# A change to a kernel

A Trainium2 kernel in raw Bass. Each change is traced through the code before it is run; then its result is given, and at the end why.

## The inputs

From the reference program:

~~~python
kernel_name = 'mk_gps_d1_gnn_r8_c3a2b9'
~~~

The reference program's inputs, by name, type and shape:

~~~text
x: float32 [384, 1024]
src: int32 [6144]
dst: int32 [6144]
edge_type_5: int32 [6144]
L0_gnn_edge_type_weights: float32 [4]
L0_gnn_wq: float32 [1024, 1024]
L0_gnn_bq: float32 [1024]
L0_gnn_wk: float32 [1024, 1024]
L0_gnn_bk: float32 [1024]
L0_gnn_wv: float32 [1024, 1024]
L0_gnn_bv: float32 [1024]
L0_gnn_wiq: float32 [1024, 1024]
L0_gnn_biq: float32 [1024]
L0_gnn_wik: float32 [1024, 1024]
L0_gnn_bik: float32 [1024]
L0_gnn_wiv: float32 [1024, 1024]
L0_gnn_biv: float32 [1024]
L0_gnn_wo: float32 [1024, 1024]
L0_gnn_bo: float32 [1024]
L0_mix_Wq: float32 [1024, 1024]
L0_mix_Wk: float32 [1024, 1024]
L0_mix_Wv: float32 [1024, 1024]
L0_mix_Wo: float32 [1024, 1024]
L0_mix_Wf: float32 [256, 64]
L0_ffn_Wr: float32 [1024, 8]
L0_ffn_br: float32 [8]
L0_ffn_W1: float32 [8, 1024, 2048]
L0_ffn_b1: float32 [8, 2048]
L0_ffn_W2: float32 [8, 2048, 1024]
L0_ffn_b2: float32 [8, 1024]
~~~

## The kernel

This version passes the check below. Parts that the changes do not touch are left out, as marked.

~~~python
from contextlib import ExitStack
import concourse.bass as bass
from concourse import mybir
F32 = mybir.dt.float32
F32R = mybir.dt.float32r
BF16 = mybir.dt.bfloat16
I32 = mybir.dt.int32
U32 = mybir.dt.uint32
ALU = mybir.AluOpType
ACT = mybir.ActivationFunctionType
AX = mybir.AxisListType
P = 128
N = 384
NT = N // P
DM = 1024
KT = DM // P
H = 16
HD = DM // H
FD = 256
E = 6144
EB = 3
ET = E // P // EB
NE = 8
DF = 2048
FT = DF // P
SLOTS = P
ROUNDS = -(-N // SLOTS)
MORE = 1 + (ROUNDS - 1) * NE
EPS = 1e-5
NEG = -1e30
SCALE = HD ** -0.5
PIECE = KT * P
UNIT = 2 * PIECE
RAW = 4
TURN = 2 * RAW
SPLIT = 4
AHEAD = 3
BANKS = 4
TURNS = 11
C = N
LAYER_PIECES = TURNS * TURN
PAIRS = TURN
T_V, V2, T_Q, Q2, T_K, K2, OUT = (PAIRS + 2 * TURN + i * TURN for i in range(7))
WIDE = {k for first, count in ((0, 4), (V2, 4), (OUT, 8)) for k in range(first, first + 2 * count, 2)}
EDGE_AT = [T_V + 6, T_V + 7, *range(V2, T_Q, 2), *range(T_Q, T_K + 2)]
EDGE_SLOT = {k: s for s, k in enumerate(EDGE_AT)}
UNITS = 16
F_TURNS = UNITS // RAW
F_PIECES = 2 * UNITS
FIRST2 = 4
MIX_AT = FIRST2 + 1
WO = OUT + TURN
UP = 3
EDGE_STEPS = 26
MASK_STEPS = 14
PRE = 4
def build(nc, x, edges, etw, bias, wall, wf, wr, br, wffn, bffn, yrows, out):
    rows = yrows
    y_dram = nc.dram_tensor("y_rows", (NE * C, DM), F32, kind="Internal").ap()
    b_dram = nc.dram_tensor("b_dram", (3, NE * 3 * KT, P), BF16, kind="Internal").ap()
    with ExitStack() as ctx:
        def sb(name, shape, dt=F32):
            return ctx.enter_context(nc.sbuf_tensor(name, shape, dt))
        def sem(name):
            return ctx.enter_context(nc.semaphore(name))
        bank = [ctx.enter_context(nc.psum_tensor(f"bank{i}", [P, 512], F32)) for i in range(2 * BANKS)]
        raw = sb("raw", [P, RAW, UNIT])
# ... lines 68 to 110 left out
        hi_ring = [whi[:, i:i + 2, :].rearrange("p a n -> p (a n)") for i in (0, 2)] + [a_all[:, i * UNIT:(i + 1) * UNIT] for i in (0, 1)]
        lo_ring = [wlo[:, i:i + 2, :].rearrange("p a n -> p (a n)") for i in (0, 2)] + [m[:, 2 * UNIT:3 * UNIT] for m in (a_all, t_all)]
# ... lines 113 to 163 left out
        raw_in = [sem(f"raw_in{i}") for i in range(RAW)]
        consts = sem("consts")
        hi_done = sem("hi_done")
        lo_done = sem("lo_done")
# ... lines 168 to 284 left out
        def gp_bank(name, i):
            return bank[BANKS + gp[name, i] % BANKS]
        def gp_take(eng, name, i):
            n = gp[name, i] - BANKS
            if n >= 0:
                eng.wait_ge(gp_act if gp_by[n] == "act" else gp_dve, gp_by[:n + 1].count(gp_by[n]))
        def gp_wait(eng, name, i):
            eng.wait_ge(gp_full, gp[name, i] + 1)
# ... lines 293 to 295 left out
        proj_bank = [bank[3], bank[7]]
        starts = [k for k in range(LAYER_PIECES) if k - 1 not in WIDE]
        fill_start = {h: K2 + FIRST2 + h for h in range(KT - FIRST2)}
        fill_start.update({MIX_AT + 3 * j: OUT + 2 * j for j in range(4)})
        fill_start[H + 1] = WO
        def width(k):
            return 2 if k in WIDE else 1
        def ahead(k):
            before = starts[starts.index(k) - 1] if k else 0
            return [n for n in starts if before < n + width(n) - SPLIT <= k]
        def part(k):
            return raw[:, (k // 2) % RAW, (k % 2) * PIECE:(k % 2 + width(k)) * PIECE]
        def ring(m, k):
            return m[:, k % SPLIT:k % SPLIT + width(k), :].rearrange("p a n -> p (a n)")
        def take(eng, n):
            j = n - (K2 - V2 + 2 * NT)
            if j >= 0:
                if j >= 2:
                    eng.wait_ge(evicted, 4 * KT + j - 1)
            elif n in (0, 1):
                eng.wait_ge(qk_lo, 2 * KT - 1 + n)
            elif n in (2, 3):
                eng.wait_ge(gp_dve, gp_by[:gp["feat", 4 * H - 6 + n] + 1].count("dve"))
            elif n == 6:
                eng.wait_ge(mix_done, H)
            elif n == 7:
                eng.wait_ge(mix_done, H)
            elif n - 4 < KT:
                eng.wait_ge(evicted, n - 4 + 1)
            elif n - 4 < KT + 2 * NT:
                eng.wait_ge(v2_done, n - 4 - KT + 1)
            else:
                eng.wait_ge(evicted, n - 4 - 2 * NT + 1)
        def ring_bank(n):
            j = n - (K2 - V2 + 2 * NT)
            if j >= 0:
                return proj_bank[j % 2]
            return bank[2 + n] if n < 4 else bank[(2 + n) % 4]
        def feature(h, i):
            g, part_ = i % 2, i // 2
            b = gp_bank("feat", 4 * h + i)
            if h % 2:
                return qf[g][:, part_, :], b[:, 0:N]
            if part_ == 0:
                return kf[g][:, 0:2, :], b[:, :].rearrange("p (t f) -> p t f", t=2)
            return kf[g][:, 2, :], b[:, 0:FD]
        def kv_bank(g):
            return bank[0][:, 2 * P * (g % 2):2 * P * (g % 2) + 2 * (HD + 1)]
        block = ctx.enter_context(nc.Block())
        @block.sync
        def _(sp):
            for t in range(NT):
                sp.dma_start(x_tok[:, t, :], x[t]).then_inc(in_x[t], 16)
            def fetch(n):
                sp.wait_ge(lo_done, 2 * n + 2)
                dst = raw[:, n % RAW, :]
                quarter = dst.rearrange("p (j n) -> p j n", j=4)
                k = 2 * n
                if k < PAIRS or V2 <= k < T_Q:
                    first, m = (8, n) if k < PAIRS else (32, n - V2 // 2)
                    for i in range(2):
                        src = wall[first + m // 2 * 2 + i].rearrange("p (f h n) -> p f h n", f=2, h=2)
                        sp.dma_start(quarter[:, 2 * i:2 * i + 2, :], src[:, :, m % 2, :]).then_inc(raw_in[n % RAW], 16)
                elif k < T_V:
                    c = n - PAIRS // 2
                    for i in range(2):
                        sp.dma_start(dst[:, i * PIECE:(i + 1) * PIECE],
                                     wall[4 * i + c // 2][:, c % 2 * PIECE:(c % 2 + 1) * PIECE]).then_inc(raw_in[n % RAW], 16)
                elif k < OUT:
                    first = 28 if k < V2 else 12 + (k - T_Q) // TURN * 4
                    sp.dma_start(dst, wall[first + n % 4]).then_inc(raw_in[n % RAW], 32)
                else:
                    m = n - OUT // 2
                    o = m % 2
                    src = wall[36 + o * 4:40 + o * 4].rearrange("j p (w h n) -> p j w h n", w=2, h=2)
                    sp.dma_start(quarter, src[:, :, 1 - m // 4, m // 2 % 2, :]).then_inc(raw_in[n % RAW], 32)
            fetch(0)
            for dst, src in ((biases[:, :], bias), (wr_sb[:, :, :], wr), (br_sb[:, :], br), (etw_sb[:, :], etw),
                             (wf_sb[0:HD, :], wf), (wf_sb[HD:P, :], wf), (bffn_sb[:, :], bffn.rearrange("p e g -> p (e g)"))):
                sp.dma_start(dst, src).then_inc(in_small, 16)
            sp.wait_ge(consts, 1)
            for n in range(LAYER_PIECES // 2):
                if n:
                    fetch(n)
                z = n - RAW
                if 0 <= z < NE * C // P:
                    sp.dma_start(rows[z * P:(z + 1) * P, :].rearrange("p (a n) -> p a n", a=8),
                                 zero[:, :].rearrange("p (a n) -> p a n", a=1).to_broadcast([P, 8, 128])).then_inc(zeroed, 16)
                elif NE * C // P <= z < NE * C // P + NE:
                    e = z - NE * C // P
                    sp.dma_start(y_dram[e * C + SLOTS:(e + 1) * C, :].rearrange("(p r) (a n) -> p (r a) n", p=P, a=8),
                                 zero[:, :].rearrange("p (a n) -> p a n", a=1).to_broadcast([P, (ROUNDS - 1) * 8, 128])).then_inc(zeroed, 16)
            def unit(g, u, e):
                sp.wait_ge(lo_done, g * F_PIECES + LAYER_PIECES + 2 * u + 2)
                dst = raw[:, u % RAW, :].rearrange("p (j n) -> p j n", j=4)
                if u < 8:
                    for i in range(2):
                        src = wffn[bass.ds(e * UNITS + u // 2 * 2 + i, 1)].rearrange("a p (f h n) -> (a p) f h n", f=2, h=2)
                        sp.dma_start(dst[:, 2 * i:2 * i + 2, :], src[:, :, u % 2, :]).then_inc(raw_in[u % RAW], 16)
                else:
                    src = wffn[bass.ds(e * UNITS + u // 4 * 4, 4)].rearrange("j p (q n) -> p j q n", q=4)
                    sp.dma_start(dst, src[:, :, u % 4, :]).then_inc(raw_in[u % RAW], 32)
            def expert(g, e, e_next, row):
                for u in range(PRE, UNITS):
                    unit(g, u, e)
                    if u == UNITS // 2 and row is not None:
                        sp.wait_ge(x_turned, 2 * g + 2)
                        sp.wait_ge(scattered, 16 * 2 * NT)
                        sp.dma_start(x_slot, rows[bass.ds(row, SLOTS), :]).then_inc(x_in, 16)
                if e_next is not None:
                    for u in range(PRE):
                        unit(g + 1, u, e_next)
            sp.wait_ge(b_out, 32)
            sp.wait_ge(b_zero, 1)
            sp.dma_start(b16[0:3 * NE, :], b_dram.rearrange("n (e g) p -> (n e) (g p)", e=NE)).then_inc(b_in, 16)
            for u in range(PRE):
                unit(0, u, 0)
            with sp.Fori(0, NE - 1) as g:
                expert(g, g, g + 1, (g + 1) * C)
            sp.wait_ge(busy_ready, 4)
            busiest = sp.value_load(extra[0:1, 0:1], min_val=0, max_val=NE - 1)
            more = sp.value_load(over[0:1, 0:1], min_val=0, max_val=1)
            expert(NE - 1, NE - 1, busiest, busiest * C + SLOTS)
            with sp.If(more > 0):
                expert(NE, busiest, 0, SLOTS)
                for r in range(1, ROUNDS):
                    with sp.Fori(0, NE - 1) as e:
                        expert(r * NE + e + 1, e, e + 1, (e + 1) * C + r * SLOTS)
                    if r + 1 < ROUNDS:
                        expert(r * NE + NE, NE - 1, 0, (r + 1) * SLOTS)
                    else:
                        expert(r * NE + NE, NE - 1, busiest, busiest * C + SLOTS)
            expert(more * MORE + NE, busiest, None, None)
            for o in range(2):
                for t in range(NT):
                    sp.wait_ge(fin, NT * o + t + 1)
                    sp.dma_start(out[t][:, o * 512:(o + 1) * 512], x_tok[:, t, o * 512:(o + 1) * 512]).then_inc(stored, 16)
            sp.wait_ge(stored, 16 * 2 * NT)
        @block.gpsimd
        def _(pool):
            pool.memset(zero[:, :], 0.0).then_inc(consts, 1)
            pool.memset(ident[:, :], 0.0).then_inc(consts, 1)
# ... lines 438 to 462 left out
            for n in range(3):
# ... lines 464 to 466 left out
                if n < 2:
                    pool.wait_ge(b_parts, 3 * n + 2)
                    pool.tensor_tensor(b_left, b_left if n else bffn_sb[:, :], b_part[n], ALU.subtract).then_inc(b_parts, 1)
                    pool.wait_ge(b_parts, 3 * n + 3)
            def expert(g, e):
                pool.wait_ge(biased, g + 1)
                pool.tensor_copy(pick[:, :], picks[:, bass.ds(e, 1)].to_broadcast([P, P])).then_inc(pick_ready, 1)
            for h in range(H + 4):
                if h < H:
                    pool.wait_ge(qf_hi, h + 1)
                    pool.tensor_tensor(qf_s[h % 2][:, 1, :, :], qf[h % 2], qf_s[h % 2][:, 0, :, :].bitcast(F32), ALU.subtract).then_inc(qf_lo, 1)
                if h % 2 == 1 and h >= 5:
                    c = (h - 5) // 2
# ... lines 480 to 501 left out
            def split2_lo(c):
                for m in range(2):
                    pool.wait_ge(qk_hi, 2 * KT + 2 * c + m + 1)
                    pool.tensor_tensor(qk2[:, m, 1, :], dense[:, m * KT + c, :], qk2[:, m, 0, :].bitcast(F32), ALU.subtract)\
                        .then_inc(qk_lo, 1)
            def mo_low(kh, n):
                pool.wait_ge(mo_hi, n)
                hi_, lo_ = mo_s[kh]
                pool.tensor_tensor(lo_, moT[:, 4 * kh:4 * kh + 4, :], hi_.bitcast(F32), ALU.subtract).then_inc(mo_lo, 1)
            mo_low(1, 1)
            split2_lo(0)
            for h in range(H + 3):
                if h % 2 == 1 and (h + 1) // 2 < KT:
                    split2_lo((h + 1) // 2)
                if h % 2 == 0 and h >= 4:
                    c = (h - 4) // 2
                    pool.wait_ge(av_hi, c + 1)
                    pool.tensor_tensor(T_lo[:, c, :], norm[:, 1, :], T_hi[:, c, :].bitcast(F32), ALU.subtract).then_inc(av_done, 1)
                if 1 <= h <= H:
                    g = h - 1
                    pool.wait_ge(v_hi, g + 1)
                    pool.tensor_tensor(v_s[:, :, 1, :], v_tok[:, :, g, 0:HD], v_s[:, :, 0, :].bitcast(F32), ALU.subtract).then_inc(v_lo, 1)
                if h == FIRST2:
                    mo_low(0, 2)
# ... lines 526 to 531 left out
            for c in range(2):
                for t in range(NT):
                    pool.indirect_dma_start(out=rows, out_offset=bass.IndirectOffsetOnAxis(ap=posi[:, c, t:t + 1].bitcast(U32), axis=0),
                                            in_=mo_t[:, t, :], in_offset=None).then_inc(scattered, 16)
            pool.wait_ge(busy_ready, 4)
# ... lines 537 to 546 left out
            for t in range(NT):
                for c in range(2):
                    pool.indirect_dma_start(out=yg[2 * t + c], out_offset=None, in_=y_dram,
                                            in_offset=bass.IndirectOffsetOnAxis(ap=posg[:, c, t:t + 1].bitcast(U32), axis=0)).then_inc(got[2 * t + c], 16)
        @block.scalar
        def _(act):
            seq = [0]
            def link(ins):
                seq[0] += 1
                ins.then_inc(act_seq, 1)
                act.wait_ge(act_seq, seq[0])
            def hi(k):
                if k % 2 == 0:
                    act.wait_ge(raw_in[(k // 2) % RAW], (k // TURN + 1) * 32)
                act.wait_ge(used, k + width(k))
                act.activation(ring(whi, k), part(k), ACT.Copy).then_inc(hi_done, width(k))
            def v_out(o):
                for t in range(NT):
                    if t < NT - 1:
                        act.wait_ge(v_full, (NT - 1) * o + t + 1)
                    else:
                        act.wait_ge(used, 4 * o + 4 + SPLIT)
                    act.activation(v_tok[:, t, H // 2 * o:H // 2 * (o + 1), 0:HD],
                                   bank[NT * o + t][:, :].rearrange("p (h d) -> p h d", d=HD), ACT.Copy).then_inc(v_done, 1)
            def qk_high(c, m):
                if c >= 2:
                    act.wait_ge(gp_full, gp["feat", 8 * (c - 2) + 7] + 1)
                act.wait_ge(used, PAIRS + 2 * c + m + 1 + SPLIT)
                act.activation(qk[c % 2][:, m, 0, :], bank[2 + m][:, 0:N], ACT.Copy).then_inc(qk_hi, 1)
            def t_high(first, n, j, b):
                act.wait_ge(used, first + j + 1 + SPLIT)
                act.activation(T_hi[:, j, :], ring_bank(n)[:, 0:N], ACT.Identity,
                               bias=biases[:, b * KT + j:b * KT + j + 1]).then_inc(t_hi_done, 1)
# ... lines 580 to 582 left out
            for i in range(KT):
                gp_wait(act, "xnT", i)
                act.activation(A_hi[:, i, :], gp_bank("xnT", i)[:, 0:N], ACT.Copy).then_inc(hi_copy, 1)
            hi(2)
            act.wait_ge(in_small, 16 * 7)
            act.activation(wf_s[:, 0, :], wf_sb[:, :], ACT.Copy).then_inc(wf_split, 1)
            act.wait_ge(sp_abs, 1)
            link(act.activation(small[:, 40:44], small[:, 36:40], ACT.Exp, scale=-1.0))
# ... lines 591 to 594 left out
            for n in range(3):
                for i in range(2):
                    w = min(P, NE * 3 * KT - i * P)
                    r = 2 * n + i
                    act.activation(b_turn[0:w, n, i, :], bank[3 + r // 4][0:w, r % 4 * P:(r % 4 + 1) * P], ACT.Copy).then_inc(b_copied, 1)
            act.wait_ge(b_copied, 6)
            for i in range(2):
# ... lines 602 to 613 left out
            def kv_high(g):
                own, other = (slice(HD * (p % 2), HD * (p % 2) + HD) for p in (g, g + 1))
                b = kv_bank(g).rearrange("p (f d) -> p f d", f=2)
                act.wait_ge(kv_full, g // 2 * 2 + 2)
                if g >= 2:
                    act.wait_ge(mix_full, g - 1)
                act.activation(kv[g % 2][:, 0, :, own], b[:, :, 0:HD], ACT.Copy)
                act.activation(kv[g % 2][:, 0, :, other], b[:, :, HD:HD + 1].to_broadcast([P, 2, HD]), ACT.Copy).then_inc(kv_hi, 1)
            def features(h):
                if h >= 2 and h % 2 == 0:
                    act.wait_ge(kv_full, h)
                elif h >= 3:
                    act.wait_ge(qf_lo, h - 1)
                for i in range(4):
                    dst, src = feature(h, i)
                    gp_wait(act, "feat", 4 * h + i)
                    act.activation(dst, src, ACT.Relu, scale=-1.0).then_inc(feat_relu, 1)
                    act.wait_ge(feat_relu, 4 * h + i + 1)
                    act.activation(dst, dst, ACT.Exp, scale=-1.0).then_inc(feat_exp, 1)
                if h % 2:
                    act.wait_ge(feat_done, h + 1)
                    if h >= 3:
                        act.wait_ge(mix_full, h - 1)
                    for g in range(2):
                        act.activation(qf_s[g][:, 0, :, :], qf[g], ACT.Copy).then_inc(qf_hi, 1)
            for h in range(H + 2):
                k = PAIRS + 2 + h
# ... lines 641 to 653 left out
            def mo_high(kh):
                act.activation(mo_s[kh][0], moT[:, 4 * kh:4 * kh + 4, :], ACT.Copy).then_inc(mo_hi, 1)
            def split2_hi(c):
                if c >= 1:
                    act.wait_ge(sc_full, NT * 2 * c)
                act.wait_ge(evicted, 4 * KT + c + 1)
                for m in range(2):
                    act.activation(qk2[:, m, 0, :], dense[:, m * KT + c, :], ACT.Copy).then_inc(qk_hi, 1)
            for k in starts:
                if k < PAIRS + 2 + H + 2 or k >= K2 + FIRST2:
                    continue
                for n in ahead(k):
# ... lines 666 to 673 left out
                if k < V2:
                    if k == T_V + 4:
                        act.wait_ge(gp_full, gp["feat", 4 * H - 1] + 1)
                    t_high(T_V, k - T_V, k - T_V, 4)
                elif k < T_Q:
                    o = (k - V2) // 4
                    if (k - V2) % 4 == 2:
                        for t in range(NT):
# ... lines 682 to 687 left out
                            act.activation(v_tok[:, t, H // 2 * o:H // 2 * (o + 1), 0:HD],
                                           ring_bank(KT + NT * o + t)[:, :].rearrange("p (h d) -> p h d", d=HD), ACT.Copy).then_inc(v2_done, 1)
                elif k < Q2:
                    t_high(T_Q, k - V2 + 2 * NT, k - T_Q, 0)
                elif T_K <= k < K2:
                    t_high(T_K, k - V2 + 2 * NT, k - T_K, 2)
            act.wait_ge(biv_ready, 4)
            for h in range(H + 3):
                if 2 <= h < H + 2:
                    g = h - 2
                    act.wait_ge(pt_full, NT * g + NT)
                    act.activation(probT[:, 0, NT - 1, :], pt_bank[NT - 1][:, 0:N], ACT.Copy).then_inc(pt_hi, 1)
                if h % 2 == 1 and (h + 1) // 2 < KT:
                    split2_hi((h + 1) // 2)
                if h == FIRST2:
                    act.wait_ge(used, OUT + SPLIT)
                    mo_high(0)
                for n in ahead(fill_start[h]) if h in fill_start else ():
                    hi(n)
                if h % 2 == 0 and h >= 4:
                    c = (h - 4) // 2
                    act.wait_ge(used, (OUT if c < KT // 2 else OUT + 4) + SPLIT)
                    act.wait_ge(av_sum, 2 * c + 2)
                    act.activation(T_hi[:, c, :], norm[:, 1, :], ACT.Copy).then_inc(av_hi, 1)
                if h < H:
                    for t in range(NT):
                        act.wait_ge(sc_done, NT * h + t + 1)
                        act.activation(prob[h % 2][:, t, :], prob[h % 2][:, t, :], ACT.Exp, scale=-1.0,
                                       bias=small[:, 64 + 16 * (h % 2) + t:65 + 16 * (h % 2) + t],
                                       accum_out=small[:, 68 + 16 * (h % 2) + t:69 + 16 * (h % 2) + t]).then_inc(exp_done, 1)
                if 1 <= h <= H:
                    g = h - 1
                    for t in range(NT - 1):
                        act.wait_ge(pt_full, NT * g + t + 1)
                        act.activation(probT[:, 0, t, :], pt_bank[t][:, 0:N], ACT.Copy).then_inc(pt_hi, 1)
                if 2 <= h < H + 2:
                    g = h - 2
                    act.wait_ge(av_full, g + 1)
                    if g >= 1:
                        act.wait_ge(av_sum, g)
                    act.activation(norm[0:HD, 0, :], av_bank[HD:P, 0:N], ACT.Identity,
                                   bias=biv2[HD:P, g // 2, g % 2:g % 2 + 1]).then_inc(av_left, 1)
                if 1 <= h <= H:
                    act.activation(v_s[:, :, 0, :], v_tok[:, :, h - 1, 0:HD], ACT.Copy).then_inc(v_hi, 1)
                if h < H:
                    act.wait_ge(inv_ready, h + 1)
                    for t in range(1, NT):
                        i = 76 + 16 * (h % 2) + t
                        last = act.activation(prob[h % 2][:, t, :], prob[h % 2][:, t, :], ACT.Copy, scale=small[:, i:i + 1])
                    last.then_inc(prob_act, 1)
            def x2_copy(c):
                act.wait_ge(x2_turned, c + 1)
                act.activation(dense[:, c, :], bank[(0, 1, 3, 7)[c % 4]][:, 0:N], ACT.Copy).then_inc(x2_out, 1)
            def hi_f(g, u):
                act.wait_ge(raw_in[u % RAW], g * F_TURNS * 32 + (TURNS * 32 + (u // RAW + 1) * 32))
                act.wait_ge(used, g * F_PIECES + LAYER_PIECES + SPLIT + 2 * (u - UP))
                act.activation(hi_ring[u % RAW], raw[:, u % RAW, :], ACT.Copy).then_inc(hi_done, 2)
            for k in starts[starts.index(WO) + 1:]:
                for n in ahead(k):
                    hi(n)
            act.wait_ge(used, LAYER_PIECES - 2 + SPLIT)
            hi_f(0, 0)
            for c in range(KT // 2):
                x2_copy(c)
            act.activation(small[:, 156:157], ident[:, 0:1], ACT.Sqrt)
            for c in range(KT // 2, KT):
                x2_copy(c)
            act.wait_ge(var_ready, 2)
            act.activation(small[:, 8:8 + NT], small[:, 4:4 + NT], ACT.Sqrt).then_inc(std_ready, 1)
            act.wait_ge(used, LAYER_PIECES + SPLIT)
            hi_f(0, 1)
            act.wait_ge(nm_ready, 1)
            for t in range(NT):
                act.activation(mo_t[:, t, :], x_tok[:, t, :], ACT.Identity, bias=small[:, 148 + t:149 + t], scale=small[:, t:t + 1]).then_inc(xl_ready, 1)
            hi_f(0, 2)
            def x_high(p):
                for j in range(2):
                    act.wait_ge(x_turned, 2 * p + j + 1)
                    act.activation(xt[:, 4 * j:4 * j + 4, 0, :], bank[6 + j][:, :].rearrange("p (k c) -> p k c", k=4), ACT.Copy).then_inc(x_hi, 1)
            def h_copy(g, b):
                act.wait_ge(used, g * F_PIECES + LAYER_PIECES + SPLIT + 4 * b + 4)
                act.activation(h_row[:, b % 2, :], bank[b % 2][:, :], ACT.Copy).then_inc(h_copied, 1)
            def h_high(g, b):
                act.wait_ge(h_turned, 4 * g + b + 1)
                act.activation(hid[:, 4 * b:4 * b + 4, 0, :], bank[4 + b % 2][:, :].rearrange("p (k c) -> p k c", k=4), ACT.Relu).then_inc(h_hi, 1)
            def y_copy(g, i):
                act.wait_ge(used, g * F_PIECES + LAYER_PIECES + SPLIT + 24 + 8 * i)
                if i == 0:
                    act.wait_ge(y_in, g * 32 + 32)
                act.activation(y_row[:, i * 512:(i + 1) * 512], bank[2 + i][:, :], ACT.Copy).then_inc(y_copied, 1)
            def y_store(g, i, row):
                y_copy(g, i)
                act.wait_ge(y_copied, 2 * g + i + 3)
                act.dma_start(y_dram[bass.ds(row, SLOTS), i * 512:(i + 1) * 512], y_row[:, i * 512:(i + 1) * 512]).then_inc(y_in, 16)
            def expert(g, row):
                for u in range(UNITS):
                    if u in (2, 4, 6, 8):
                        h_copy(g, u // 2 - 1)
                    if u in (3, 5, 7, 9):
                        h_high(g, u // 2 - 1)
                    if row is None and u == 8:
                        act.wait_ge(y_in, g * 32 + 32)
                        act.wait_ge(g_turned, 1)
                        act.activation(backT, bank[6][:, 0:N].rearrange("p (t n) -> p t n", t=NT), ACT.Copy).then_inc(g_out, 1)
                    if u == 12:
                        if row is None:
                            y_copy(g, 0)
                        else:
                            y_store(g, 0, row)
                    if u == 14 and row is not None:
                        x_high(g + 1)
                    if row is not None or u + UP < UNITS:
                        hi_f(g, u + UP)
                if row is None:
                    y_copy(g, 1)
                else:
                    y_store(g, 1, row)
            act.sem_inc(y_copied, 2)
            act.sem_inc(y_in, 32)
            act.wait_ge(zeroed, 16 * (NE * C // P + NE))
            x_high(0)
# ... lines 809 to 822 left out
        def _(pe):
            def piece(k, dst, rhs_hi, rhs_lo, half=None):
                if half != 1:
                    pe.wait_ge(lo_done, k + 1 + TURN)
                w_hi = ring(whi, k).rearrange("p (c o) -> p c o", c=KT)
                w_lo = ring(wlo, k).rearrange("p (c o) -> p c o", c=KT)
                for c in range(KT) if half is None else range(4 * half, 4 * half + 4):
                    pe.matmul(dst, w_hi[:, c, :], rhs_hi[:, c, :], start=(c == 0), stop=False)
                    pe.matmul(dst, w_hi[:, c, :], rhs_lo[:, c, :], start=False, stop=False)
                    last = pe.matmul(dst, w_lo[:, c, :], rhs_hi[:, c, :], start=False, stop=(c == KT - 1))
                if half != 0:
                    last.then_inc(used, 1)
            def wide(k, t, dst, x_hi, x_lo, first, last, chunks=range(4)):
                pe.wait_ge(lo_done, k + 2 + TURN)
                w_hi = ring(whi, k).rearrange("p (j c n) -> p c j n", j=4, c=4)
                w_lo = ring(wlo, k).rearrange("p (j c n) -> p c j n", j=4, c=4)
                out4 = dst[:, :].rearrange("p (j n) -> p j n", j=4)
                tok = slice(t * P, (t + 1) * P)
                for c in chunks:
                    pe.matmul(out4, x_hi[:, c, tok], w_hi[:, c, :, :], start=(first and c == 0), stop=False)
                    pe.matmul(out4, x_hi[:, c, tok], w_lo[:, c, :, :], start=False, stop=False)
                    ins = pe.matmul(out4, x_lo[:, c, tok], w_hi[:, c, :, :], start=False, stop=(last and c == 3))
                return ins
            pe.sem_inc(used, SPLIT)
            pe.sem_inc(biased, 1)
            pe.wait_ge(consts, 6)
            pe.wait_ge(xn_ready, NT)
# ... lines 850 to 889 left out
            def mix(g):
                pe.wait_ge(kv_ready, g + 1)
                if g >= 2:
                    pe.wait_ge(mix_done, g - 1)
                pe.wait_ge(qf_lo, g + 1)
                for n, (kv_part, q_part) in enumerate(((0, 0), (0, 1), (1, 0))):
                    for f in range(2):
                        last = pe.matmul(bank[1 - g % 2][:, 0:N], kv[g % 2][:, kv_part, f, :], qf_s[g % 2][:, q_part, f, :],
                                         start=(n == 0 and f == 0), stop=(n == 2 and f == 1))
                last.then_inc(mix_full, 1)
# ... lines 900 to 1007 left out
            def wo_tile(m, t):
                o, kh = m % 2, m // 2
                ins = wide(WO + 2 * m, t, bank[BANKS * o + t], T_hi[:, 4 * kh:4 * kh + 4], T_lo[:, 4 * kh:4 * kh + 4], kh == 0, kh == 1)
                if t == NT - 1:
                    ins.then_inc(used, 2)
                elif kh == 1:
                    ins.then_inc(x2_full, 1)
# ... lines 1015 to 1066 left out
            def turn_x2(chunks, tiles):
                for c in chunks:
                    b = bank[(0, 1, 3, 7)[c % 4]]
                    if c >= KT // 2 and 0 in tiles:
                        pe.wait_ge(x2_out, c - KT // 2 + 1)
                    for t in tiles:
                        ins = pe.transpose(b[:, t * P:(t + 1) * P], x_tok[:, t, c * P:(c + 1) * P], ident[:, :])
                    if NT - 1 in tiles:
                        ins.then_inc(x2_turned, 1)
            def score(chunks):
                for c in chunks:
                    pe.wait_ge(x2_out, c + 1)
                    for t in range(NT):
                        ins = pe.matmul(bank[2][:, t * NE:(t + 1) * NE], dense[:, c, t * P:(t + 1) * P], wr_sb[:, c, :],
                                        start=False, stop=True, skip_group_check=True)
                return ins
# ... lines 1083 to 1117 left out
            def turn_x(p):
                pe.wait_ge(x_in, 16 * p)
                for j in range(2):
                    for k in range(4):
                        last = pe.transpose(bank[6 + j][:, k * P:(k + 1) * P], x_slot[:, (4 * j + k) * P:(4 * j + k + 1) * P], ident[:, :])
                    last.then_inc(x_turned, 1)
            def turn_h(g, b):
                pe.wait_ge(h_copied, 4 * g + b + 1)
                if b >= 2:
                    pe.wait_ge(h_lo, 4 * g + b - 1)
                for k in range(4):
                    last = pe.transpose(bank[4 + b % 2][:, k * P:(k + 1) * P], h_row[:, b % 2, k * P:(k + 1) * P], ident[:, :])
                last.then_inc(h_turned, 1)
            def bias_row(b, col, final):
                return pe.matmul(bank[b][:, :], pick2 if final else pick[:, :], b16[:, col:col + 512], start=True, stop=False)
            def unit(g, u, b, lhs, final):
                pe.wait_ge(lo_done, g * F_PIECES + LAYER_PIECES + TURN + 2 * u + 2)
                w_hi, w_lo = (m[u % RAW].rearrange("p (j c n) -> p c j n", j=4, c=4) for m in (hi_ring, lo_ring))
                for c in range(4):
                    for n, (x_part, w) in enumerate(((0, w_hi), (0, w_lo), (1, w_hi))):
                        last = pe.matmul(bank[b][:, :].rearrange("p (j n) -> p j n", j=4), lhs[:, c, x_part, :], w[:, c, :, :],
                                         start=False, stop=(final and c == 3 and n == 2))
                last.then_inc(used, 2)
            def combine(g, i):
                pe.wait_ge(y_copied, 2 * g + i + 3)
                for t in range(NT):
                    pe.matmul(bank[(0, 1, 4, 5, 6, 7)[NT * i + t]][:, :], backT[:, t, :], y_row[:, i * 512:(i + 1) * 512],
                              start=True, stop=True).then_inc(comb_full, 1)
            def expert(g, final):
                pe.wait_ge(x_lo, 2 * g + 1)
                if final:
                    pe.wait_ge(pick2_ready, 1)
                else:
                    pe.wait_ge(pick_ready, g + 1)
                if final:
                    pe.wait_ge(g_ready, 1)
                    for t in range(NT):
                        last = pe.transpose(bank[6][:, t * P:(t + 1) * P], back[:, t, :], ident[:, :])
                    last.then_inc(g_turned, 1)
                for b in range(4):
                    bias_row(b % 2, 512 * b, final)
                    unit(g, 2 * b, b % 2, xt[:, 0:4], False)
                    if b == 0:
                        pe.wait_ge(x_lo, 2 * g + 2)
                    if b >= 1:
                        turn_h(g, b - 1)
                    unit(g, 2 * b + 1, b % 2, xt[:, 4:8], True)
                for i in range(2):
                    pe.wait_ge(y_copied, 2 * g + i + 1)
                    ins = bias_row(2 + i, DF + 512 * i, final)
                    if i == 1:
                        ins.then_inc(biased, 1)
                    for q in range(4):
                        if i == 0:
                            pe.wait_ge(h_lo, 4 * g + q + 1)
                        unit(g, 8 + 4 * i + q, 2 + i, hid[:, 4 * q:4 * q + 4], q == 3)
                        if i == 0 and q == 0:
                            turn_h(g, 3)
                        if i == 1 and q == 0 and not final:
                            turn_x(g + 1)
                        if i == 1 and q == 1 and final:
                            pe.wait_ge(g_out, 1)
                            combine(g, 0)
                if final:
                    combine(g, 1)
# ... lines 1183 to 1192 left out
        def _(dve):
            seq = [0]
            def link(ins):
                seq[0] += 1
                ins.then_inc(dve_seq, 1)
                dve.wait_ge(dve_seq, seq[0])
            dve.sem_inc(lo_done, TURN)
            def lo(k):
                dve.wait_ge(hi_done, k + width(k))
                dve.tensor_tensor(ring(wlo, k), part(k), ring(whi, k).bitcast(F32), ALU.subtract).then_inc(lo_done, width(k))
            mv = small[:, 12:12 + 2 * NT].rearrange("p (t a) -> p t a", a=2)
            st = small[:, 96:96 + 12 * NT].rearrange("p (t a b) -> p t a b", a=2, b=6)
# ... lines 1205 to 1224 left out
            for t in range(NT):
                dve.tensor_scalar(mo_t[:, t, :], x_tok[:, t, :], mv[:, t, 0:1], small[:, t:t + 1], ALU.subtract, ALU.mult).then_inc(xn_ready, 1)
            lo(0)
            for i in range(KT):
# ... lines 1229 to 1239 left out
            dve.wait_ge(wf_split, 1)
            dve.tensor_tensor(wf_s[:, 1, :], wf_sb[:, :], wf_s[:, 0, :].bitcast(F32), ALU.subtract).then_inc(wf_split, 1)
            neg, ab, ln = small[:, 32:36], small[:, 36:40], small[:, 44:48]
            link(dve.tensor_scalar(neg, etw_sb[:, :], -1.0, None, ALU.mult))
# ... lines 1244 to 1263 left out
            def qk_low(c, m):
                dve.wait_ge(qk_hi, 2 * c + m + 1)
                dve.tensor_tensor(qk[c % 2][:, m, 1, :], bank[2 + m][:, 0:N], qk[c % 2][:, m, 0, :].bitcast(F32), ALU.subtract).then_inc(qk_lo, 1)
            def t_low(n, j, b):
                dve.wait_ge(t_hi_done, j + 1 + (0 if n < KT else KT if n < Q2 - V2 + 2 * NT else 2 * KT))
                dve.scalar_tensor_tensor(out=T_lo[:, j, :], in0=ring_bank(n)[:, 0:N], scalar=biases[:, b * KT + j:b * KT + j + 1],
                                         in1=T_hi[:, j, :].bitcast(F32), op0=ALU.add, op1=ALU.subtract).then_inc(evicted, 1)
            qk_low(0, 0)
            lo(12)
            qk_low(0, 1)
            def mix_out(g):
                own, other = (slice(HD * (p % 2), HD * (p % 2) + HD) for p in (g, g + 1))
                o = bank[1 - g % 2]
                dve.wait_ge(mix_full, g + 1)
                if g >= 4:
                    dve.wait_ge(mix_norm, (g - 4) // 2 + 1)
                dve.tensor_scalar(norm[own, g // 2 % 2, :], o[other, 0:N], 1e-6, None, ALU.add).then_inc(norm_ready, 1)
                dve.tensor_copy(moT[own, g // 2, :], o[own, 0:N]).then_inc(mix_done, 1)
            def invert(c, half):
                dve.wait_ge(norm_ready, 2 * c + 2)
                n = norm[:, c % 2, half * N // 2:(half + 1) * N // 2]
                dve.reciprocal(n, n).then_inc(norm_inv, 1)
            for h in range(H + 2):
# ... lines 1287 to 1292 left out
                for g in (h - 2, h - 1) if h >= 2 and h % 2 == 0 else ():
# ... lines 1294 to 1297 left out
                    dve.tensor_tensor(kv[g % 2][:, 1, :, other], b[:, :, HD:HD + 1].to_broadcast([P, 2, HD]),
                                      kv[g % 2][:, 0, :, other].bitcast(F32), ALU.subtract).then_inc(kv_ready, 1)
                if k < T_V:
                    qk_low(h // 2 + 1, h % 2)
# ... lines 1302 to 1304 left out
                if h < H:
                    for i in range(4):
                        dst, src = feature(h, i)
                        dve.wait_ge(feat_exp, 4 * h + i + 1)
                        dve.scalar_tensor_tensor(out=dst, in0=src, scalar=0.0, in1=dst, op0=ALU.max, op1=ALU.add).then_inc(gp_dve, 1)
                        if i == 3:
                            dve.wait_ge(gp_dve, gp_by[:gp["feat", 4 * h + i] + 1].count("dve"))
                            dve.sem_inc(feat_done, 1)
                if h >= 3:
                    invert((h - 3) // 2, (h - 3) % 2)
# ... lines 1315 to 1322 left out
            def edge_step(ins):
                steps[0] += 1
                ins.then_inc(edup_done, 1)
                dve.wait_ge(edup_done, steps[0])
            def edge_keys(m):
# ... lines 1328 to 1335 left out
                edge_step(dve.tensor_tensor(ekey, ekey, ed, ALU.add))
                dve.sem_inc(ekey_ready, 1)
                edge_step(dve.tensor_scalar(eval_, ety, 0.0, 4.0, ALU.is_equal, ALU.mult))
                edge_step(dve.tensor_tensor(eval_, eval_, ety, ALU.add))
# ... lines 1340 to 1342 left out
            def evict2(k):
                first, b = (Q2, 1) if k < T_K else (K2, 3)
                dve.wait_ge(used, k + 1 + SPLIT)
                dve.tensor_scalar(dense[:, b // 2 * KT + k - first, :], ring_bank(k - V2 + 2 * NT)[:, 0:N],
                                  biases[:, b * KT + k - first:b * KT + k - first + 1], None, ALU.add).then_inc(evicted, 1)
            def edge_hots(m, q):
                if 4 * m + q >= 2:
                    dve.wait_ge(hots_used, 4 * m + q - 1)
                for i in range(4):
                    c = 4 * q + i
                    dve.tensor_scalar(hot_s[q % 2][:, i, :], node_iota, es[:, c:c + 1], None, ALU.is_equal)
                    last = dve.tensor_scalar(hot_d[q % 2][:, i, :], node_iota, ed[:, c:c + 1], eval_[:, c:c + 1], ALU.is_equal, ALU.mult)
                last.then_inc(hots_ready, 1)
# ... lines 1356 to 1371 left out
                def step(ins):
                    steps[0] += 1
                    ins.then_inc(mask_steps, 1)
                    dve.wait_ge(mask_steps, m * MASK_STEPS + steps[0])
# ... lines 1376 to 1388 left out
            for k in starts:
                if k < PAIRS + 2 + H + 2 or k >= K2 + FIRST2:
                    continue
                for i in ahead(k):
# ... lines 1393 to 1399 left out
                if k < V2:
                    if k == T_V + 4:
                        dve.wait_ge(mix_full, H)
                    t_low(n, k - T_V, 4)
                elif T_Q <= k < Q2:
                    t_low(n, k - T_Q, 0)
                elif T_K <= k < K2:
                    t_low(n, k - T_K, 2)
                elif k >= T_Q:
                    evict2(k)
                if m >= 0:
# ... lines 1411 to 1418 left out
            def low_p(g, t):
                dve.wait_ge(pt_hi, NT * g + t + 1)
                dve.tensor_tensor(probT[:, 1, t, :], pt_bank[t][:, 0:N], probT[:, 0, t, :].bitcast(F32), ALU.subtract).then_inc(pt_lo, 1)
            for h in range(H + 2):
                s = 64 + 16 * (h % 2)
                for t in range(NT):
                    if t == NT - 1 and h >= 2:
                        low_p(h - 2, NT - 1)
                    if h < H:
                        dve.wait_ge(sc_full, NT * h + t + 1)
                        dve.tensor_tensor_reduce(out=prob[h % 2][:, t, :], in0=sc_bank[t][:, 0:N], in1=mask8[:, t, :],
                                                 scale=-SCALE, scalar=3e38, op0=ALU.add, op1=ALU.min,
                                                 accum_out=small[:, s + t:s + t + 1]).then_inc(sc_done, 1)
                if 1 <= h <= KT - FIRST2:
                    evict2(K2 + FIRST2 + h - 1)
                i = h - 1 - MIX_AT
                if 0 <= i < 4 * NT:
                    j, t = divmod(i, NT)
                    if t < NT - 1:
                        dve.wait_ge(mixo_full, (NT - 1) * j + t + 1)
                    else:
                        dve.wait_ge(used, OUT + 2 * j + 2 + SPLIT)
                    r = x_tok[:, t, j % 2 * 512:(j % 2 + 1) * 512]
                    dve.tensor_tensor(r, proj_bank[i % 2][:, :], r, ALU.add).then_inc(mixo_added, 1)
                for n in ahead(fill_start[h]) if h in fill_start else ():
                    lo(n)
                if 1 <= h <= H:
                    for t in range(NT - 1):
                        low_p(h - 1, t)
                if h < H:
                    dve.wait_ge(exp_done, NT * h + NT)
                    dve.reciprocal(small[:, s + 12:s + 12 + NT], small[:, s + 4:s + 4 + NT]).then_inc(inv_ready, 1)
                    dve.wait_ge(inv_ready, h + 1)
                    dve.tensor_scalar(prob[h % 2][:, 0, :], prob[h % 2][:, 0, :], small[:, s + 12:s + 13], None, ALU.mult).then_inc(prob_ready, 1)
                if h >= 2:
                    g = h - 2
                    if g % 2 == 0 and g >= 2:
                        dve.wait_ge(av_done, g // 2)
                    dve.wait_ge(av_left, g + 1)
                    dve.tensor_tensor(norm[HD * (g % 2):HD * (g % 2) + HD, 1, :], av_bank[0:HD, 0:N], norm[0:HD, 0, :], ALU.add)\
                       .then_inc(av_sum, 1)
            def lo_f(g, u):
                dve.wait_ge(hi_done, g * F_PIECES + LAYER_PIECES + 2 * u + 2)
                dve.tensor_tensor(lo_ring[u % RAW], raw[:, u % RAW, :], hi_ring[u % RAW].bitcast(F32), ALU.subtract)\
                   .then_inc(lo_done, 2)
            for k in range(WO + 2, LAYER_PIECES, 2):
                for n in ahead(k):
                    lo(n)
            for o in range(2):
                for t in range(NT):
                    if t < NT - 1:
                        dve.wait_ge(x2_full, (NT - 1) * o + t + 1)
                    else:
                        dve.wait_ge(used, LAYER_PIECES - 2 + 2 * o + SPLIT)
                    r = x_tok[:, t, o * 512:(o + 1) * 512]
                    dve.tensor_tensor(r, bank[BANKS * o + t][:, :], r, ALU.add).then_inc(x2_added, 1)
                dve.wait_ge(x2_added, NT * o + NT)
                for t in range(NT):
                    last = dve.bn_stats(st[:, t, o, :], x_tok[:, t, o * 512:(o + 1) * 512])
                if o == 0:
                    lo_f(0, 0)
            link(last)
            inverse_std(1)
            negr, nmr = small[:, 144:144 + NT], small[:, 148:148 + NT]
            link(dve.tensor_scalar(negr, small[:, 0:NT], -1.0, None, ALU.mult))
            dve.tensor_tensor(nmr, mv[:, :, 0], negr, ALU.mult).then_inc(nm_ready, 1)
            cen, ex, wsm, srt = (rt[:, i] for i in range(4))
            sel = rt[:, 4:6]
            tm = rt[:, 6:8]
            ti = rt[:, 8]
            csum = small[:, 136:144]
            dve.wait_ge(logits, 1)
            for t in range(NT):
                last = dve.scalar_tensor_tensor(out=ex[:, t, :], in0=csum, scalar=mv[:, t, 0:1], in1=bank[2][:, t * NE:(t + 1) * NE],
                                                op0=ALU.mult, op1=ALU.subtract)
            link(last)
            for t in range(NT):
                last = dve.scalar_tensor_tensor(out=cen[:, t, :], in0=ex[:, t, :], scalar=negr[:, t:t + 1], in1=br_sb[:, :],
                                                op0=ALU.mult, op1=ALU.add)
            link(last)
            for t in range(NT):
                last = dve.max(srt[:, t, :], cen[:, t, :])
            link(last)
            for t in range(NT):
                last = dve.max_index(top_i[:, t, :], srt[:, t, :], cen[:, t, :])
            link(last)
# ... lines 1505 to 1521 left out
            def x_low(p):
                for j in range(2):
                    dve.wait_ge(x_hi, 2 * p + j + 1)
                    dve.tensor_tensor(xt[:, 4 * j:4 * j + 4, 1, :], bank[6 + j][:, :].rearrange("p (k c) -> p k c", k=4),
                                      xt[:, 4 * j:4 * j + 4, 0, :].bitcast(F32), ALU.subtract).then_inc(x_lo, 1)
            def h_low(g, b):
                dve.wait_ge(h_hi, 4 * g + b + 1)
                dve.scalar_tensor_tensor(out=hid[:, 4 * b:4 * b + 4, 1, :], in0=bank[4 + b % 2][:, :].rearrange("p (k c) -> p k c", k=4), scalar=0.0,
                                         in1=hid[:, 4 * b:4 * b + 4, 0, :].bitcast(F32), op0=ALU.max, op1=ALU.subtract).then_inc(h_lo, 1)
            def add_row(t, c):
                dve.wait_ge(got[2 * t + c], 16)
                link(dve.scalar_tensor_tensor(out=x_tok[:, t, :], in0=yg[2 * t + c], scalar=wgt[:, c, t:t + 1],
                                              in1=x_tok[:, t, :], op0=ALU.mult, op1=ALU.add))
            def expert(g, final):
                for u in range(UNITS):
                    if u in (3, 5, 7, 9):
                        h_low(g, u // 2 - 1)
                    if u == 14 and not final:
                        x_low(g + 1)
                    if final and u + UP == UNITS - 1:
                        for i in range(NT):
                            add_row(i // 2, i % 2)
                    if not final or u + UP < UNITS:
                        lo_f(g, u + UP)
            x_low(0)
            dve.tensor_tensor(cen, srt, srt[:, :, 0:1].to_broadcast([P, NT, NE]), ALU.subtract).then_inc(cent, 1)
            cnt_s, top, owner = (busy[:, i, :] for i in range(3))
            link(dve.tensor_copy(cnt_s, cnt))
# ... lines 1550 to 1577 left out
            link(dve.tensor_tensor(w8, wgt, is8, ALU.mult))
            link(dve.tensor_tensor(wgt, wgt, w8, ALU.subtract))
            link(dve.tensor_tensor(w8[:, 0, :], w8[:, 0, :], w8[:, 1, :], ALU.add))
            link(dve.tensor_tensor(val[:, 0, :], val[:, 0, :], val[:, 1, :], ALU.add))
# ... lines 1582 to 1598 left out
def kernel(**inputs):
# ... lines 1600 to 1603 left out
    def pieces(w):
        return w.reshape(KT, P, KT, P).transpose(0, 3, 2, 1).reshape(KT, P, PIECE)
    def units(p):
        return p.reshape(-1, 2, P, PIECE).transpose(0, 2, 1, 3).reshape(-1, P, UNIT)
    def columns(v):
        return v.reshape(-1, P).T
    g = {k[7:]: v for k, v in a.items() if k.startswith("L0_gnn_")}
    first = [a["L0_mix_Wq"], a["L0_mix_Wk"], a["L0_mix_Wv"], g["wq"], g["wiq"], g["wk"], g["wik"], g["wv"], g["wiv"]]
# ... lines 1612 to 1614 left out
    w2 = a["L0_ffn_W2"].reshape(NE, 2, KT, P, KT, P).transpose(0, 4, 1, 3, 2, 5).reshape(NE, 2 * KT, P, PIECE)
    wffn = units(np.concatenate([w1, w2], axis=1).reshape(-1, P, PIECE))
    edges = np.stack([v.reshape(EB, ET, P) for v in (a["src"], a["dst"], a["edge_type_5"])], axis=1)
    arrays = {
# ... lines 1619 to 1631 left out
    aps = {k[3:]: nc.dram_tensor(k, v.shape, mybir.dt.from_np(v.dtype), kind="ExternalInput").ap() for k, v in arrays.items()}
    yrows = nc.dram_tensor("yrows", (NE * C, DM), F32, kind="Internal").ap()
    out = nc.dram_tensor("out", (NT, P, DM), F32, kind="ExternalOutput").ap()
# ... lines 1635 to 1638 left out
~~~

## The check

Each version is built for the chip and then run in the instruction-level simulator with its race detector on. The run must end, and the outputs must be finite and agree with the reference within bounds. A version can fail by a data race, a semaphore race, a deadlock, NaN or inf, wrong values, a read of memory that it has not written, or a refusal by the build. The simulator fills memory that was never written with NaN and refuses most reads of bytes that still belong to an earlier tile. The race detector takes semaphore waits and drains, with what follows from them, as order. Queue order serves between TensorE's matmuls and transposes, except in the row-tile case below; on another engine it does not order a compute instruction's write after an earlier compute instruction's read, whatever the distance. It also counts as data races, when nothing orders them, two engines on one PSUM bank and 32-partition quadrant, reads included; two matmuls from different row tiles of one tiling mode into one bank and quadrant; and two Pool instructions in which different Q7 cores both read or both write the same 16 partitions, the cores being counted from each operand's start partition. A wait on an engine's compute instruction covers its earlier compute instructions. Most reads of SBUF or PSUM bytes last written under another tensor's name are refused, padding included.

## Change 1, to the kernel above

~~~diff
--- before.py
+++ after.py
@@ -341,6 +341,14 @@
             return kf[g][:, 2, :], b[:, 0:FD]
         def kv_bank(g):
             return bank[0][:, 2 * P * (g % 2):2 * P * (g % 2) + 2 * (HD + 1)]
+        def ring_f(m, u):
+            return m[u % RAW].rearrange("p (j n) -> p j n", j=4)
+        def raw_f(u):
+            w = u % UNITS
+            if w >= 8:
+                return raw[:, u % RAW, :].rearrange("p (j n) -> p j n", j=4)
+            pair = raw[:, u % RAW - w % 2:u % RAW - w % 2 + 2, :].rearrange("p i (f h n) -> p h (i f) n", f=2, h=2)
+            return pair[:, w % 2]
         block = ctx.enter_context(nc.Block())
         @block.sync
         def _(sp):
@@ -386,13 +394,15 @@
                     sp.dma_start(y_dram[e * C + SLOTS:(e + 1) * C, :].rearrange("(p r) (a n) -> p (r a) n", p=P, a=8),
                                  zero[:, :].rearrange("p (a n) -> p a n", a=1).to_broadcast([P, (ROUNDS - 1) * 8, 128])).then_inc(zeroed, 16)
             def unit(g, u, e):
-                sp.wait_ge(lo_done, g * F_PIECES + LAYER_PIECES + 2 * u + 2)
                 dst = raw[:, u % RAW, :].rearrange("p (j n) -> p j n", j=4)
-                if u < 8:
+                if u < 8 and u % 2 == 0:
+                    sp.wait_ge(lo_done, g * F_PIECES + LAYER_PIECES + 2 * u + 4)
                     for i in range(2):
-                        src = wffn[bass.ds(e * UNITS + u // 2 * 2 + i, 1)].rearrange("a p (f h n) -> (a p) f h n", f=2, h=2)
-                        sp.dma_start(dst[:, 2 * i:2 * i + 2, :], src[:, :, u % 2, :]).then_inc(raw_in[u % RAW], 16)
-                else:
+                        src = wffn[bass.ds(e * UNITS + u + i, 1)].rearrange("a p n -> (a p) n")
+                        sp.dma_start(raw[:, u % RAW + i, :], src).then_inc(raw_in[u % RAW], 16)
+                    sp.sem_inc(raw_in[u % RAW + 1], 32)
+                elif u >= 8:
+                    sp.wait_ge(lo_done, g * F_PIECES + LAYER_PIECES + 2 * u + 2)
                     src = wffn[bass.ds(e * UNITS + u // 4 * 4, 4)].rearrange("j p (q n) -> p j q n", q=4)
                     sp.dma_start(dst, src[:, :, u % 4, :]).then_inc(raw_in[u % RAW], 32)
             def expert(g, e, e_next, row):
@@ -739,9 +749,11 @@
                 act.wait_ge(x2_turned, c + 1)
                 act.activation(dense[:, c, :], bank[(0, 1, 3, 7)[c % 4]][:, 0:N], ACT.Copy).then_inc(x2_out, 1)
             def hi_f(g, u):
-                act.wait_ge(raw_in[u % RAW], g * F_TURNS * 32 + (TURNS * 32 + (u // RAW + 1) * 32))
+                w = u % UNITS
+                if w >= 8 or w % 2 == 0:
+                    act.wait_ge(raw_in[u % RAW], g * F_TURNS * 32 + (TURNS * 32 + (u // RAW + 1) * 32))
                 act.wait_ge(used, g * F_PIECES + LAYER_PIECES + SPLIT + 2 * (u - UP))
-                act.activation(hi_ring[u % RAW], raw[:, u % RAW, :], ACT.Copy).then_inc(hi_done, 2)
+                act.activation(ring_f(hi_ring, u), raw_f(u), ACT.Copy).then_inc(hi_done, 2)
             for k in starts[starts.index(WO) + 1:]:
                 for n in ahead(k):
                     hi(n)
@@ -1459,7 +1471,7 @@
                        .then_inc(av_sum, 1)
             def lo_f(g, u):
                 dve.wait_ge(hi_done, g * F_PIECES + LAYER_PIECES + 2 * u + 2)
-                dve.tensor_tensor(lo_ring[u % RAW], raw[:, u % RAW, :], hi_ring[u % RAW].bitcast(F32), ALU.subtract)\
+                dve.tensor_tensor(ring_f(lo_ring, u), raw_f(u), ring_f(hi_ring, u).bitcast(F32), ALU.subtract)\
                    .then_inc(lo_done, 2)
             for k in range(WO + 2, LAYER_PIECES, 2):
                 for n in ahead(k):
~~~

### Trace

1. The diff, hunk by hunk.
- Hunk 1 adds `ring_f(m, u)`, a `[P, 4, 512]` view of ring slot `u % RAW`, and `raw_f(u)`. For `w >= 8` this is one slot of `raw`. For `w < 8` it is a strided view over a pair of slots.
- Hunk 2, SP `unit`: an even `u < 8` waits for `lo_done` at `+ 2 * u + 4`, loads two whole `wffn` rows into slots `u % 4` and `u % 4 + 1`, both counting on `raw_in[u % 4]`, and adds 32 to `raw_in[u % 4 + 1]`. An odd `u < 8` issues nothing. Units `u >= 8` keep the wait at `+ 2 * u + 2`.
- Hunk 3, ACT `hi_f`: the `raw_in` wait is dropped for odd `w < 8`, and the operands become `ring_f` and `raw_f`.
- Hunk 4, DVE `lo_f`: the same new operands.

2. Constants: `RAW` 4, `UNIT` 2048, `TURN` 8, `LAYER_PIECES` 88, `F_PIECES` 32, `F_TURNS` 4, `UP` 3, `OUT` 72, `WO` 80. `dve.sem_inc(lo_done, TURN)` starts `lo_done` at 8, so it stands at 96 after the layer pieces and at 98 + 32g + 2u after `lo_f(g, u)`. The old SP wait, 90 + 32g + 2u, is `lo_f(g, u - 4)`. The new pair wait, 92 + 32g + 2u, is `lo_f(g, u - 3)`.

3. Shapes and values. In `"p i (f h n) -> p h (i f) n"`, `i` steps 2048, `f` 1024, `h` 512, and `n` counts 512. Can `(i f)` be one dimension? 2048 = 2 × 1024, so it is a single step of 1024 with count 4. All operands are SBUF, start at partition 0 and have shape `[P, 4, 512]`. The old quarter `2i + f` held `src_i[f, u % 2]` of row `u // 2 * 2 + i`. The new `pair[:, w % 2]` at index `2i + f` gives the same elements, with rows `u + i` for even `u`. The mapping into the rings is preserved.

4. Slots read by each unit. `u % RAW - w % 2` is the pair's base. Units 0 and 1 read slots 0 and 1, units 2 and 3 slots 2 and 3, units 4 and 5 slots 0 and 1, units 6 and 7 slots 2 and 3. An odd unit reads columns 512:1024 and 1536:2048 of both slots, so it now reads the even slot as well. Units 8 to 15 read slot `u % 4` alone. ACT and DVE call with `u + UP` up to 18, where `w` is 0, 1, 2 and the slots agree with the next expert's pairs.

5. Read after write for `hi_f`. `hi_f(0, 0)` waits for `raw_in[0] >= 352 + 32 = 384`. The layer gives 352 and the two pair DMAs 16 each, so 384 needs both rows complete. `hi_f(0, 1)` has no `raw_in` wait; is its data landed? It follows `hi_f(0, 0)` in the ACT stream, whose wait covered both slots. `hi_f(g, 16)` waits for 128g + 352 + 160 = 128(g + 1) + 384, the next expert's first pair, and `hi_f(g, 17)` comes behind it. `lo_f` waits on `hi_done`, which carries that order on to DVE.

6. The sequencer increments. `raw_in[1]` gets 32 at `u = 0`, 32 at `u = 4`, and 32 from each DMA of units 9 and 13, 128 per expert as the waits expect. `hi_f(0, 9)` waits for 352 + 96 = 448, which needs both increments and the whole unit 9 DMA. Unit 13's DMA is held until `lo_f(0, 9)`, so it cannot fill the count. Is the first increment ordered after the last layer wait on `raw_in[1]`? That wait is in `hi(82)` (352); `unit(0, 0)` waits for `lo_done >= 92`, which is `lo(82)` (8 + 84), and `lo(82)` follows `hi(82)` through `hi_done`. For `unit(g + 1, 0)` the wait is `lo_f(g, 13)`, behind the wait in `hi_f(g, 13)`. `raw_in[3]` runs two units later in the same way. No semaphore race arises here.

7. Write after read for the pair loads. `unit(0, 0)` at 92 follows `lo(80)` and `lo(82)`, the last readers of slots 0 and 1. `unit(0, 2)` at 96 follows `lo(86)`. `unit(0, 4)` at 100 is `lo_f(0, 1)`, the last reader of pair 0. `unit(0, 6)` at 104 is `lo_f(0, 3)`. `unit(1, 0)` at 124 is `lo_f(0, 13)`, covering units 12 and 13. The `+ 4` closes each of these.

8. Write after read for the first single loads. `unit(0, 8)` runs `sp.wait_ge(lo_done, g * F_PIECES + LAYER_PIECES + 2 * u + 2)` with 88 + 16 + 2 = 106, which is `lo_f(0, 4)` (98 + 8). It then writes all 2048 columns of slot 0. Has every reader of slot 0 finished? By step 4, `hi_f(0, 5)` and `lo_f(0, 5)` read slot 0 at columns 512:1024 and 1536:2048, and `lo_f(0, 5)` completes only at 108. Does an earlier SP wait reach them? The last one is `unit(0, 6)` at 104; unit 7 issues nothing; the `x_turned` and `scattered` waits under `if u == UNITS // 2` come after `unit(g, u, e)`. `lo_f(0, 4)` itself depends only on `hi_done >= 98`, which is `hi_f(0, 4)`. Nothing puts `hi_f(0, 5)` or `lo_f(0, 5)` before this DMA, and neither waits for it. A DMA write and two engine reads of the same SBUF bytes are unordered: a data race.

9. The remaining singles. Unit 9 writes slot 1 after 108, `lo_f(0, 5)`, and is safe. Unit 10 writes slot 2 after 110, `lo_f(0, 6)`, while unit 7 still reads slot 2 until 112: the fault of step 8 again. Unit 11 waits for 112 and is safe. Units 12 to 15 follow single readers 8 to 11, where `u - 4` is the right predecessor. The same two gaps recur for every `g`, the last expert included, since all counts shift by 32.

10. Deadlock. The pair loads wait one unit later than before. `unit(g, 6)` now waits for what the old unit 7 waited for, and `unit(g + 1, 2)` for what the old unit 3 did, at the same place ahead of SP's other waits. Does the awaited `lo_f(u - 3)` depend on pair `u`? It needs `hi_f(u - 3)`, fed by the pair loaded at `u - 4` or by an earlier single, and `used` at unit `u - 7`. `hi_f(g, 16)` needs `lo_f(g, 13)`, which DVE issues at loop `u = 10`, ahead of anything that depends on `hi_f(g, 16)`. No cycle forms on the printed lines. The calls of `lo_f(0, 1)`, `lo_f(0, 2)` and the ACT and DVE expert drivers are left out.

11. Weighing. The views are legal, the mapping is right, and the semaphore counts balance. The missing order between the unit 8 DMA into slot 0 and the reads of unit 5 holds on every schedule and is met in expert 0; the unit 10 against unit 7 gap follows it. Wrong weights would be a consequence that depends on timing, so they rank below. The run is expected to stop with a data race on `raw[:, 0, :]`.

Verdict before the run: it fails with a data race (chance of passing: 3 in 100).

### Result

The version failed with a data race.

~~~text
RaceCondition: Single-core race (core 0)
WRITE(raw) without proper synchronization with prior op READ(raw) which is DVE instruction #824, but this WRITE is only synchronized with DVE instructions through #823. The current op is SDMA packets on HWDGE queue of SP (qSPDynamicHW) engines 0,1,2,3,4,5,6,7,8,9,10,11,12,13,14,15 (#111 on engine 0).
Prior Instruction I-9426 : DVE TensorTensor out=[dt.float32r@wlo_set+2048:[[4096, 128], [1, 2048]]] in=[dt.float32@raw_set+512:[[8192, 128], [1024, 4], [1, 512]], dt.float32@whi_set+2048:[[4096, 128], [1, 2048]]] op=AluOpType.subtract  update:S[lo_done]+=2
Current Instruction I-264 :  SP DMACopy out=[dt.float32@raw_set:[[8192, 128], [512, 4], [1, 512]], R64[SP_bcreg0_lo:SP_bcreg0_hi]] in=[dt.float32@in_wffn_set:R[SP_tmp_262][[2048, 128], [262144, 4], [1, 512]], R64[SP_bcreg0_lo:SP_bcreg0_hi]] queue=qSPDynamicHW mode=Copy oob_is_err=True cce_op=AluOpType.bypass single_packet=False ant_dge_precooked=True  update:S[raw_in0]+=32
  Fi
~~~

## Trying a fix

Step 8 found it: I-264 is the unit 8 DMA (`raw_in0`), I-9426 the unit 5 read (`raw_set+512`, `wlo_set+2048`), DVE #824 against #823. Units 8 and 10 need `lo_f` of units 5 and 7. The single-load wait supplies that; step 9 names unit 10.

~~~diff
--- before.py
+++ after.py
@@ -403,5 +403,5 @@
                     sp.sem_inc(raw_in[u % RAW + 1], 32)
                 elif u >= 8:
-                    sp.wait_ge(lo_done, g * F_PIECES + LAYER_PIECES + 2 * u + 2)
+                    sp.wait_ge(lo_done, g * F_PIECES + LAYER_PIECES + 2 * u + (4 if u in (8, 10) else 2))
                     src = wffn[bass.ds(e * UNITS + u // 4 * 4, 4)].rearrange("j p (q n) -> p j q n", q=4)
                     sp.dma_start(dst, src[:, :, u % 4, :]).then_inc(raw_in[u % RAW], 32)
~~~

In expert 0 the waits become 108 and 112, the counts of `lo_f(0, 5)` and `lo_f(0, 7)`, whose `hi_done` waits also cover ACT's reads. Later experts shift by 32. The new risk is a deadlock, but these `lo_f` calls need only pairs already loaded and `used` of units 2 and 4, and units 9 and 11 already wait for the same counts. A hidden fault in the sequencer increments or left-out drivers remains possible but unlikely. Chance of passing: 90 in 100.

The patched version passed the check.

The pass confirms the order for units 8 and 10 together; neither alone was tested, and the patched version was not run on a chip. The patch cures the fault. It gives up the overlap of those loads with the reads of units 5 and 7. The forecast's "`used` of units 2 and 4" is wrong: `hi_f(0, 5)` waits for 96, unit 1; `hi_f(0, 7)` for 100, unit 3. "need only" also omits `h_copy` and `h_high`.

## Why change 1 failed

The rule, from the check: a DMA write must be ordered, by semaphore waits or drains and what follows from them, after every earlier read of its bytes by a compute instruction. Before the change the single-load wait sufficed because each unit read only its own slot, last read by unit `u - 4`.

A chip would be exposed too: the Trainium skill, "Trainium Architecture — The Big Picture", calls unsynchronised concurrent access to the same memory a real hazard, so unit 5 could read unit 8's weights (not run).

The trace in hindsight. The verdict before the run was right, and by the real cause. Step 8 decided it, resting on the slot map of step 4; both hold. The second fault, unit 10 against unit 7 in step 9, is not reported by the message. The patched version does not have it, and a version with only unit 8 repaired was not run. Step 10 rested partly on left-out lines, the calls of `lo_f(0, 1)` and `lo_f(0, 2)` and of the expert drivers; the simulator pass of the patched version shows no deadlock, semaphore race or wrong values there.

To carry over. When a change lets one consumer read more than one slot of a ring, recompute the last reader of every slot and check each refill's wait against it, including the loads whose lines the change left as they were, at the point where the paired pattern gives way to the single one.
